# Graph attention layer followed by a top-2 routed mixture of experts

A Trainium2 kernel in raw Bass, and a series of changes to it. Each change is traced through the code, then its result is given.

The kernel normalises each graph, runs masked eight-head attention, adds the result to `x_all`, normalises again and routes every token to two experts. `run_steps` gives each compute engine the same software-pipelined sequence of steps, partly unrolled and partly in a `Fori` loop; at step t the engines work on graphs at different offsets, and routing goes by quads of four graphs. The Pool engine scatters token rows from `rows` into the DRAM tensor `slots` at the places in `slot_out`, while the Activation and Vector engines split the expert weights into `w12_hi` and `w12_lo`. `run_tiles` then runs the expert matmuls over tiles of 128 rows, the Pool engine scatters the products in its own loop, and the Vector engine adds each token's pair of rows. Counted semaphores alone order the engines, and several of them also make an engine wait for its own earlier instructions.

## The inputs

The reference program's inputs, by name, type and shape:

~~~text
x: float32 [64, 128, 128]
adj: float32 [64, 128, 128]
L0_gnn_Wq: float32 [128, 128]
L0_gnn_bq: float32 [128]
L0_gnn_Wk: float32 [128, 128]
L0_gnn_bk: float32 [128]
L0_gnn_Wv: float32 [128, 128]
L0_gnn_bv: float32 [128]
L0_gnn_Wo: float32 [128, 128]
L0_gnn_bo: float32 [128]
L0_ffn_gate_w: float32 [128, 16]
L0_ffn_gate_b: float32 [16]
L0_ffn_w1: float32 [16, 128, 256]
L0_ffn_w2: float32 [16, 128, 256]
L0_ffn_w3: float32 [16, 256, 128]
~~~

## The kernel

This version passes the check below. Parts that the changes do not touch are left out, as marked.

~~~python
from contextlib import ExitStack
import concourse.bass as bass
from concourse import mybir
F32 = mybir.dt.float32
F32R = mybir.dt.float32r
BF16 = mybir.dt.bfloat16
I32 = mybir.dt.int32
U32 = mybir.dt.uint32
ALU = mybir.AluOpType
ACT = mybir.ActivationFunctionType
AX = mybir.AxisListType
P = 128
EPS = 1e-5
NEG = -9000000000000000.0
QUAD = 4
def static(v):
    return isinstance(v, int)
def wait(eng, sem, count):
    if not static(count) or count > 0:
        eng.wait_ge(sem, count)
def graph_attention_moe(nc, x, adj, wq, bq, wk, bk, wv, bv, wo, bo, gate_w, gate_b, w1, w2, w3, out):
    G, N, D = x.shape
    E, _, HID = w1.shape
    HEADS = 8
    HD = D // HEADS
    assert N == P and D == P and HID == 2 * P and HD == 16 and G % QUAD == 0
    QSCALE = float(HD) ** -0.5
    TOKENS = G * N
    TOPK = 2
    REGION = TOKENS + P
    ROW = D + 2
    NT_MAX = TOPK * TOKENS // P + E - 1
    RING = 16
    NT = -(-NT_MAX // RING) * RING
    FILL_ROW = E * REGION
    UP, DOWN = 2 * HID, 2 * D
    CHUNK = 4
    PAIRS = 8
    LAG = 4
    TILE_LOOP = RING + LAG
    NCHUNK = G // CHUNK
    X_FIRST = min(3 * CHUNK, G)
    STATS, APPLY, XT, QKV = 5, 4, 3, 2
    T_FIRST = -STATS
    T_LOOP = 14
    T_LOOP_END = T_LOOP + (G - STATS - T_LOOP) // QUAD * QUAD
    T_LAST = G - QUAD + 13
    assert T_LOOP_END > T_LOOP
    PIECE = 128
    PIECES = E * UP // PIECE
    SPLIT_FIRST = T_LAST + 1 - PIECES
    assert E * UP == G * N and UP == 2 * DOWN and X_FIRST - 2 <= SPLIT_FIRST < T_LOOP and T_LOOP_END <= T_LAST
    xs = nc.dram_tensor("slots", (E * REGION + P, ROW), F32, kind="Internal").ap()
    ys = nc.dram_tensor("expert_rows", (TOPK * TOKENS, D), F32, kind="Internal").ap()
    with ExitStack() as ctx:
        def sb(name, shape, dt=F32):
            return ctx.enter_context(nc.sbuf_tensor(name, shape, dt))
        def sem(name):
            return ctx.enter_context(nc.semaphore(name))
        bank = [ctx.enter_context(nc.psum_tensor(f"bank{i}", [P, 512], F32)) for i in range(8)]
        score_bank, pt_bank, misc_bank = bank[0:4], bank[4:6], bank[6:8]
        with ExitStack() as first_use:
            adj_all = first_use.enter_context(nc.sbuf_tensor("adj_all", [P, G * N], F32))
            w12_sb = first_use.enter_context(nc.sbuf_tensor("w12_sb", [P, E * UP], F32))
# ... lines 65 to 138 left out
        def wait_apart(eng, semaphore, count):
            if static(count) and count <= 0:
                return
            eng.wait_ge(semaphore, count)
            eng.sem_inc(s["apart"], 1)
        def cols(tensor, g, width=D):
            return tensor[:, g * width:(g + 1) * width] if static(g) else tensor[:, bass.ds(g * width, width)]
        def kept_at(g):
            return x2n_kept[:, g % 16, :] if static(g) else x2n_kept[:, bass.ds(g % 16, 1), :].squeeze(1)
        def live(g):
            return not static(g) or 0 <= g < G
        def upto(count, most=G):
            return min(count, most) if static(count) else count
        def run_steps(eng, step):
            for t in range(T_FIRST, T_LOOP):
                step(t, t % QUAD)
            with eng.Fori(T_LOOP, T_LOOP_END - QUAD + 1, QUAD) as t:
                for k in range(QUAD):
                    step(t + k, (T_LOOP + k) % QUAD)
            for t in range(T_LOOP_END, T_LAST + 1):
                step(t, t % QUAD)
        def run_tiles(eng, tile_step):
            first, last = -2, NT + 3
            start = TILE_LOOP
            end = start + (NT - 2 - start) // RING * RING
            for t in range(first, start):
                tile_step(t, t % RING)
            with eng.Fori(start, end - RING + 1, RING) as t:
                for k in range(RING):
                    tile_step(t + k, (start + k) % RING)
            for t in range(end, last):
                tile_step(t, t % RING)
        def piece_of(t):
            i = t - SPLIT_FIRST
            if static(i):
                return slice(i * PIECE, (i + 1) * PIECE) if i >= 0 else None
            return bass.ds(i * PIECE, PIECE)
        SCATTER_STEPS = {3: (11, (0,)), 0: (12, (1,)), 1: (13, (2, 3)), 2: (0, ())}
        def quad_of(t, offset):
            if static(t):
                q = (t - offset) // QUAD
                return q if 0 <= q < G // QUAD else None
            return t
        def quad_count(t, offset, each=1):
            if static(t):
                return each * ((t - offset) // QUAD + 1)
            return (t - (offset - QUAD)) * each // QUAD if each % QUAD else (t - (offset - QUAD)) * (each // QUAD)
        block = ctx.enter_context(nc.Block())
        @block.sync
        def _(sp):
            x_v = x.rearrange("g n d -> n g d")
            adj_v = adj.rearrange("g n m -> n g m")
            xa = x_all[:, :].rearrange("p (g d) -> p g d", d=D)
            aa = adj_all[:, :].rearrange("p (g d) -> p g d", d=N)
            sp.dma_start(xa[:, 0:X_FIRST, :], x_v[:, 0:X_FIRST, :]).then_inc(s["x_first_loaded"], 16)
            for dst, src in ((wq_sb, wq), (wk_sb, wk), (wv_sb, wv), (wo_sb, wo), (gw_sb, gate_w)):
                sp.dma_start(dst[:, :], src).then_inc(s["small_loaded"], 16)
            for j, src in ((0, bq), (1, bk), (2, bv)):
                sp.dma_start(bqkv[:, j:j + 1], src.rearrange("(p a) -> p a", a=1)).then_inc(s["small_loaded"], 16)
            for dst, src in ((bo_bc, bo), (gb_bc, gate_b)):
                sp.dma_start(dst[:, :], src.rearrange("(a d) -> a d", a=1).to_broadcast([P, dst.shape[1]])
                             ).then_inc(s["small_loaded"], 16)
            sp.dma_start(aa[:, 0:X_FIRST, :], adj_v[:, 0:X_FIRST, :]).then_inc(s["adj_first_loaded"], 16)
            sp.dma_start(xa[:, X_FIRST:G, :], x_v[:, X_FIRST:G, :]).then_inc(s["x_rest_loaded"], 16)
            sp.dma_start(aa[:, X_FIRST:G, :], adj_v[:, X_FIRST:G, :]).then_inc(s["adj_rest_loaded"], 16)
            w12_v = w12_sb[:, :].rearrange("p (e n) -> p e n", e=E)
            sp.dma_start(w12_v[:, :, 0:HID], w1.rearrange("e d h -> d e h")).then_inc(s["experts_loaded"], 16)
            sp.dma_start(w12_v[:, :, HID:UP], w2.rearrange("e d h -> d e h")).then_inc(s["experts_loaded"], 16)
            w3_v = w3_sb[:, :].rearrange("p (e n) -> p e n", e=E)
            for c in range(2):
                sp.dma_start(w3_v[:, :, c * D:(c + 1) * D],
                             w3[:, c * P:(c + 1) * P, :].rearrange("e p o -> p e o")).then_inc(s["experts_loaded"], 16)
            sp.wait_ge(s["free_i_done"], 1)
            for e in range(E):
                first = sp.value_load(next_free_i[0:1, e:e + 1], min_val=e * REGION, max_val=e * REGION + TOKENS)
                sp.dma_start(xs[bass.ds(first, P), :], fill[:, :]).then_inc(s["regions_filled"], 16)
            sp.dma_start(xs[FILL_ROW:FILL_ROW + P, :], fill[:, :]).then_inc(s["regions_filled"], 16)
            for u in range(QUAD):
                sp.wait_ge(scattered[u], 16 * TOPK * (G // QUAD))
            sp.wait_ge(s["regions_filled"], 16 * (E + 1))
            sp.wait_ge(s["table_done"], 2)
            def load_tile(t, u, first_lap):
                if not first_lap:
                    wait_apart(sp, tile_scattered[u], t - u)
                row = sp.value_load(row_at[0:1, bass.ds(t, 1)], min_val=0, max_val=FILL_ROW)
                sp.dma_start(tile_in[:, u, :], xs[bass.ds(row, P), :]).then_inc(tile_loaded[u], 16)
            for t in range(RING):
                load_tile(t, t, True)
            with sp.Fori(RING, NT - RING + 1, RING) as t:
                for k in range(RING):
                    load_tile(t + k, k, False)
            for u in range(RING):
                sp.wait_ge(tile_scattered[u], 16 * (NT // RING))
            ys_v = ys[0:TOPK * TOKENS, :].rearrange("(c g p k) d -> c p g (k d)", g=CHUNK, p=P, k=TOPK)
            out_v = out.rearrange("(c g) n d -> c n g d", g=CHUNK)
            for c in range(min(PAIRS, NCHUNK)):
                sp.dma_start(pair_rows[:, c % PAIRS], ys_v[c]).then_inc(pair_loaded[c % PAIRS], 16)
            for c in range(NCHUNK):
                sp.wait_ge(s["out_done"], c + 1)
                if c + PAIRS < NCHUNK:
                    sp.dma_start(pair_rows[:, c % PAIRS], ys_v[c + PAIRS]).then_inc(pair_loaded[c % PAIRS], 16)
                sp.dma_start(out_v[c], xa[:, c * CHUNK:(c + 1) * CHUNK, :]).then_inc(s["sum_done"], 16)
            sp.wait_ge(s["sum_done"], 16 * NCHUNK)
        @block.gpsimd
        def _(pool):
# ... lines 244 to 259 left out
            g_.iota(dest[:, :, :], [[TOPK * P, QUAD], [1, TOPK]], base=0, channel_multiplier=TOPK,
                    allow_small_or_imprecise_dtypes=True).then_inc(s["const_zeroed"], 1)
            pool.wait_ge(s["const_zeroed"], 1)
            g_.affine_select(out=ident[:, :], in_=ident[:, :], compare_op=ALU.not_equal, fill=1.0, base=0,
                             pattern=[[-1, P]], channel_multiplier=1)
# ... lines 265 to 270 left out
            g_.affine_select(out=head_of[:, :], in_=head_of[:, :], compare_op=ALU.is_ge, fill=0.0, base=0,
                             pattern=[[-HD, HEADS]], channel_multiplier=1).then_inc(s["const_zeroed"], 1)
            pool.wait_ge(s["const_zeroed"], 2)
            g_.affine_select(out=head_of[:, :], in_=head_of[:, :], compare_op=ALU.is_ge, fill=0.0, base=HD - 1,
                             pattern=[[HD, HEADS]], channel_multiplier=-1).then_inc(s["const_made"], 1)
            pool.wait_ge(s["bias_done"], 1)
            def step(t, k):
                if live(t + STATS) or live(t - 2):
                    b = (k + 1) % 2
                    if live(t + STATS):
                        wait_apart(pool, s["mv1_done"], t + STATS + 1)
                    if live(t - 2):
                        wait_apart(pool, s["mv2_done"], t - 1)
                    g_.tensor_scalar(var_eps[:, b, :], mean_var[:, b, :, 1], EPS, None, ALU.add
                                     ).then_inc(s["eps_done"], 1)
                    wait_apart(pool, s["eps_done"], t - T_FIRST + 1)
                    g_.tensor_tensor(rstd[:, b, :], var_eps[:, b, :], neg_half[:, :], ALU.pow
                                     ).then_inc(s["rstd_done"], 1)
                g = t + XT
                if live(g):
                    pool.wait_ge(s["xn_done"], g + 1)
                    g_.tensor_tensor(cols(x_all, g), cols(x_all, g), bo_bc[:, :], ALU.add).then_inc(s["x_bo_done"], 1)
                offset, us = SCATTER_STEPS[k]
                if us and quad_of(t, offset) is not None:
                    if k == 3:
                        pool.wait_ge(s["gates_done"], quad_count(t, offset))
                        pool.wait_ge(s["slot_done"], quad_count(t, offset))
                    for u in us:
                        wait_apart(pool, scattered[u], quad_count(t, offset + QUAD, 16 * TOPK))
                        g = t - offset + u if static(t) else t + (u - offset)
                        g_.tensor_copy(rows[:, u, :, D], gates[:, u, :])
                        g_.tensor_copy(rows[:, u, :, D + 1].bitcast(I32), dest[:, u, :])
                        g_.tensor_copy(slot_out[:, u, :], slot[:, u, :]).then_inc(s["rows_made"], 1)
                        wait_apart(pool, s["rows_made"], g + 1)
                        g_.tensor_scalar(dest[:, u, :], dest[:, u, :], float(QUAD * P * TOPK), None, ALU.add
                                         ).then_inc(s["dest_done"], 1)
                        wait_apart(pool, s["row_data"], g + 1)
                        for c in range(TOPK):
                            g_.indirect_dma_start(
                                out=xs, out_offset=bass.IndirectOffsetOnAxis(ap=slot_out[:, u, c:c + 1], axis=0),
                                in_=rows[:, u, c, :], in_offset=None,
                                bounds_check=FILL_ROW - 1, oob_is_err=False).then_inc(scattered[u], 16)
                        wait_apart(pool, s["dest_done"], g + 1)
            run_steps(pool, step)
            def scatter_tile(t, u):
                wait_apart(pool, s["tile_out_done"], t + 1)
                g_.indirect_dma_start(
                    out=ys, out_offset=bass.IndirectOffsetOnAxis(ap=tile_in[:, u, D + 1:D + 2].bitcast(I32), axis=0),
                    in_=tile_out[:, u, :], in_offset=None,
                    bounds_check=TOPK * TOKENS - 1, oob_is_err=False).then_inc(tile_scattered[u], 16)
            with pool.Fori(0, NT - RING + 1, RING) as t:
                for u in range(RING):
                    scatter_tile(t + u, u)
        @block.vector
        def _(dve):
            v = nc.vector
            dve.wait_ge(s["const_made"], 1)
            v.memset(q_pairs[:, :, :, :], 0.0)
            v.tensor_reduce(parity[:, :], head_of[:, :].rearrange("p (j a) -> p a j", a=2), AX.X, ALU.add
# ... lines 330 to 337 left out
            dve.wait_ge(s["bias_psum"], 1)
            v.tensor_tensor(bo_bc[:, :], misc_bank[0][:, 0:D], bo_bc[:, :], ALU.add).then_inc(s["bias_done"], 1)
            dve.wait_ge(s["x_first_loaded"], 16)
            def mark_absent(first, last):
                v.tensor_scalar(no_edge[:, first * N:last * N], adj_all[:, first * N:last * N], 0.0, None, ALU.is_le
                                ).then_inc(s["mask_done"], 1)
            def route_top2(t):
                wait_apart(dve, s["logit_done"], t - 4)
                for u in range(QUAD):
                    v.max(top_val[:, u, :], logits[:, u, :]).then_inc(s["top_val_done"], 1)
                for u in range(QUAD):
                    wait_apart(dve, s["top_val_done"], t - 8 + u + 1)
                    v.max_index(top_idx[:, u, :], top_val[:, u, :], logits[:, u, :]).then_inc(s["top_idx_done"], 1)
                v.tensor_tensor(gap[:, :], top_val[:, :, 1], top_val[:, :, 0], ALU.subtract).then_inc(s["gap_done"], 1)
            def route_onehot(t):
                dve.wait_ge(s["top_idx_done"], t - 5)
                v.tensor_copy(top_f[:, :].rearrange("p (u c) -> p u c", c=TOPK), top_idx[:, :, 0:TOPK]
                              ).then_inc(s["top_f_done"], 1)
                dve.wait_ge(s["top_f_done"], quad_count(t, 9))
                v.tensor_tensor(onehot[:, :, :, :].rearrange("p u c e -> p (u c) e"),
                                expert_iota[:, :].unsqueeze(1).to_broadcast([P, QUAD * TOPK, E]),
                                top_f[:, :].unsqueeze(2).to_broadcast([P, QUAD * TOPK, E]), ALU.is_equal
                                ).then_inc(s["onehot_done"], 1)
                dve.wait_ge(s["onehot_done"], quad_count(t, 9))
                v.tensor_tensor(chosen[:, :, :], onehot[:, :, 0, :], onehot[:, :, 1, :], ALU.add
                                ).then_inc(s["chosen_done"], 1)
            def route_slots(t, misc):
                q = quad_count(t, 10)
                rank = misc[:, 256:256 + (QUAD + 1) * E].rearrange("p (u e) -> p u e", e=E)
                dve.wait_ge(s["rank_psum"], q)
                wait(dve, s["free_done"], quad_count(t, 10 + QUAD))
                v.tensor_tensor(place[:, :, :], rank[:, 0:QUAD, :],
                                next_free[:, :].unsqueeze(1).to_broadcast([P, QUAD, E]), ALU.add
                                ).then_inc(s["place_done"], 1)
                dve.wait_ge(s["place_done"], q)
                v.tensor_tensor(next_free[:, :], rank[:, QUAD, :], next_free[:, :], ALU.add).then_inc(s["free_done"], 1)
                for c in range(TOPK):
                    hot = v.tensor_tensor(place_hot[:, :, c, :], onehot[:, :, c, :], place[:, :, :], ALU.mult)
                hot.then_inc(s["place_hot_done"], 1)
                dve.wait_ge(s["place_hot_done"], q)
                wait(dve, s["rows_made"], (q - 1) * QUAD if static(q) else t - 10)
                with nc.allow_low_precision(reason="whole numbers below 2^24, exact in float32 and int32"):
                    v.tensor_reduce(slot[:, :, :].rearrange("p u c -> p (u c)"),
                                    place_hot[:, :, :, :].rearrange("p u c e -> p (u c) e"), AX.X, ALU.add
                                    ).then_inc(s["slot_done"], 1)
                dve.wait_ge(s["gap_exp_done"], q)
                v.tensor_scalar(gap_den[:, :], gap_exp[:, :], 1.0, None, ALU.add).then_inc(s["gap_den_done"], 1)
                dve.wait_ge(s["gap_den_done"], q)
                v.reciprocal(gates[:, :, 0], gap_den[:, :]).then_inc(s["gate1_done"], 1)
                dve.wait_ge(s["gate1_done"], q)
                v.tensor_tensor(gates[:, :, 1], gates[:, :, 0], gap_exp[:, :], ALU.mult).then_inc(s["gates_done"], 1)
            def split_lo(t):
                piece = piece_of(t)
                dve.wait_ge(s["w12_hi_done"], t - SPLIT_FIRST + 1)
                v.tensor_tensor(w12_lo[:, piece], w12_sb[:, piece], w12_hi[:, piece].bitcast(F32), ALU.subtract
                                ).then_inc(s["w12_lo_done"], 1)
            def step(t, k):
                m0, m1 = misc_bank[k % 2], misc_bank[(k + 1) % 2]
# ... lines 396 to 403 left out
                def row_max(h):
                    dve.wait_ge(s["score_psum"], 2 * t + h + 1)
                    v.tensor_reduce(neg_max[:, k % 2, 4 * h:4 * h + 4],
                                    score_bank[2 * (k % 2) + h][:, :].rearrange("p (a n) -> p a n", a=4),
                                    AX.X, ALU.max, negate=True).then_inc(s["max_done"], 1)
                if live(t):
                    row_max(0)
# ... lines 411 to 431 left out
                g = t - 2
                if live(g):
                    dve.wait_ge(s["wo_psum"], g + 1)
                    dve.wait_ge(s["x_bo_done"], g + 1)
                    v.tensor_tensor(cols(x_all, g), m0[:, 0:D], cols(x_all, g), ALU.add).then_inc(s["x2_done"], 1)
                g = t + STATS
                if live(g):
                    b = (k + STATS) % 2
                    v.bn_stats(stats[:, 0, :], cols(x_all, g)).then_inc(s["stats1_done"], 1)
                    wait_apart(dve, s["stats1_done"], g + 1)
                    v.bn_aggr(mean_var[:, b, 0, :], stats[:, 0, :]).then_inc(s["mv1_done"], 1)
                g = t - 2
                if live(g):
                    wait_apart(dve, s["x2_done"], g + 1)
                    v.bn_stats(stats[:, 1, :], cols(x_all, g)).then_inc(s["stats2_done"], 1)
                    wait_apart(dve, s["stats2_done"], g + 1)
                    v.bn_aggr(mean_var[:, (k + 1) % 2, 1, :], stats[:, 1, :]).then_inc(s["mv2_done"], 1)
                if live(t):
                    row_max(1)
                if k == 0 and quad_of(t, 8) is not None:
                    if quad_of(t, 12) is not None:
                        dve.wait_ge(s["gap_exp_done"], quad_count(t, 12))
                    route_top2(t)
                if k == 1 and quad_of(t, 9) is not None:
                    route_onehot(t)
                g = t - 4
                if live(g):
# ... lines 459 to 462 left out
                    if k == 2 and quad_of(t, 10) is not None:
                        dve.wait_ge(s["rank_psum"], quad_count(t, 10))
                    v.tensor_tensor(logits[:, k, :], m1[:, P:P + E], gb_bc[:, :], ALU.add).then_inc(s["logit_done"], 1)
                g = t - 3
                if live(g):
# ... lines 468 to 483 left out
                    b = (k + 1) % 2
                    dve.wait_ge(s["rstd_done"], t - T_FIRST + 1)
                    wait(dve, s["x2T_psum"], g - 3)
                    wait(dve, s["x2n_kept"], g - 3)
                    v.tensor_scalar(x2n[:, (k + 2) % 4, :], cols(x_all, g), mean_var[:, b, 1, 0:1], rstd[:, b, 1:2],
                                    ALU.subtract, ALU.mult).then_inc(s["x2n_done"], 1)
                if piece_of(t - 1) is not None:
                    split_lo(t - 1)
            run_steps(dve, step)
            split_lo(T_LAST)
            dve.wait_ge(s["free_done"], G // QUAD)
            v.tensor_copy(next_free_i[:, :], next_free[:, :]).then_inc(s["free_i_done"], 1)
            v.tensor_tensor(counts[:, :], next_free[:, :], region_base[:, :], ALU.subtract).then_inc(s["counts_done"], 1)
            dve.wait_ge(s["counts_psum"], 1)
            v.tensor_scalar(ntiles_a[:, :], misc_bank[0][0:E, 0:1], float(P - 1), None, ALU.add).then_inc(s["nt_a"], 1)
            dve.wait_ge(s["nt_a"], 1)
            v.tensor_scalar(ntiles_i[:, :], ntiles_a[:, :], P.bit_length() - 1, None, ALU.arith_shift_right
                            ).then_inc(s["nt_i"], 1)
            dve.wait_ge(s["nt_i"], 1)
# ... lines 503 to 512 left out
            v.tensor_scalar(expert_f[:, :], misc_bank[0][0:1, 0:NT], float(E - 1), None, ALU.min)
            v.tensor_tensor(row_f[:, :], misc_bank[1][0:1, 0:NT], tile_row0[:, :], ALU.add).then_inc(s["table_f"], 1)
            dve.wait_ge(s["table_f"], 1)
            v.tensor_scalar(w_at[:, :], expert_f[:, :], float(DOWN), None, ALU.mult).then_inc(s["table_done"], 1)
            v.tensor_scalar(row_at[:, :], row_f[:, :], float(FILL_ROW), None, ALU.min).then_inc(s["table_done"], 1)
            def tile_step(t, k):
                g = t + 1
                if not static(g) or 0 <= g < NT:
                    b = (k + 1) % 2
                    dve.wait_ge(s["tile_T_hi_done"], g + 1)
                    wait(dve, s["gemm1_psum"], g - 1)
                    v.tensor_tensor(tile_T_lo[:, b, :], bank[6 + b][:, 0:P], tile_T_hi[:, b, :].bitcast(F32),
                                    ALU.subtract).then_inc(s["tile_T_lo_done"], 1)
                if not static(t) or 0 <= t < NT:
                    b = k % 2
                    dve.wait_ge(s["silu_done"], t + 1)
                    wait(dve, s["hT_psum"], t - 1)
                    v.tensor_tensor(hidden[:, b, :], silu[:, b, :], bank[b][:, HID:2 * HID], ALU.mult
                                    ).then_inc(s["hidden_done"], 1)
                g = t - 1
                if not static(g) or 0 <= g < NT:
                    b = (k + 1) % 2
                    dve.wait_ge(s["hT_psum"], g + 1)
                    wait(dve, s["gemm2_psum"], g - 1)
                    v.tensor_copy(hiddenT[:, b, :], bank[2 + b][:, 0:HID]).then_inc(s["hT_done"], 1)
            run_tiles(dve, tile_step)
            for c in range(NCHUNK):
                xc = x_all[:, c * CHUNK * D:(c + 1) * CHUNK * D].rearrange("p (g d) -> p g d", d=D)
                dve.wait_ge(pair_loaded[c % PAIRS], 16 * (c // PAIRS + 1))
                v.tensor_tensor(pair_sum[:, c % 2], pair_rows[:, c % PAIRS, :, 0:D], pair_rows[:, c % PAIRS, :, D:2 * D],
                                ALU.add).then_inc(s["table_f"], 1)
                dve.wait_ge(s["table_f"], c + 2)
                v.tensor_tensor(xc, xc, pair_sum[:, c % 2], ALU.add).then_inc(s["out_done"], 1)
        @block.scalar
        def _(act):
            a = nc.scalar
            act.wait_ge(s["const_dve"], 1)
            def step(t, k):
                m0, m1 = misc_bank[k % 2], misc_bank[(k + 1) % 2]
                def exps(h):
                    act.wait_ge(s["max_done"], 2 * t + h + 1)
                    wait(act, s["pt_psum"], 2 * (t - 2) + h + 1)
                    for i in range(4):
                        head = 4 * h + i
                        ex = a.activation(probs[:, k % 2, head, :], score_bank[2 * (k % 2) + h][:, i * P:(i + 1) * P],
                                          ACT.Exp, bias=neg_max[:, k % 2, head:head + 1])
                    ex.then_inc(s["exp_done"], 1)
                g = t - 2
                if live(g):
                    act.wait_ge(s["oT_psum"], g + 1)
                    a.copy(o_T[:, :], m1[:, 0:P]).then_inc(s["oT_done"], 1)
                if live(t):
                    exps(0)
                g = t - 1
                if live(g):
                    act.wait_ge(s["pt_psum"], 2 * g + 2)
                    wait(act, s["pv_psum"], 2 * (g - 1) + 2)
                    a.copy(probsT[:, 4:8, :], pt_bank[1][:, :].rearrange("p (h n) -> p h n", h=4)
                           ).then_inc(s["pt1_done"], 1)
                g = t + XT
                if live(g):
                    act.wait_ge(s["xT_psum"], g + 1)
                    wait(act, s["qkv_psum"], g - 1)
                    a.copy(xnT[:, (k + XT) % 2, :], m1[:, 0:P]).then_inc(s["xnT_done"], 1)
                if live(t):
                    exps(1)
                g = t - 3
                if live(g):
                    act.wait_ge(s["x2n_done"], g + 1)
                    a.copy(kept_at(g), x2n[:, (k + 1) % 4, :]).then_inc(s["x2n_kept"], 1)
                offset, us = SCATTER_STEPS[k]
                if us and quad_of(t, offset) is not None:
                    for u in us:
                        g = t - offset + u if static(t) else t + (u - offset)
                        act.wait_ge(s["x2n_kept"], g + 1)
                        if not static(g) or g >= QUAD:
                            act.wait_ge(scattered[u], quad_count(t, offset + QUAD, 16 * TOPK))
                        a.copy(rows[:, u, :, 0:D], kept_at(g).unsqueeze(1).to_broadcast([P, TOPK, D])
                               ).then_inc(s["row_data"], 1)
                if k == 1 and quad_of(t, 9) is not None:
                    q = quad_count(t, 9)
                    act.wait_ge(s["gap_done"], q)
                    wait(act, s["gates_done"], quad_count(t, 9 + QUAD))
                    a.activation(gap_exp[:, :], gap[:, :], ACT.Exp).then_inc(s["gap_exp_done"], 1)
                piece = piece_of(t)
                if piece is not None:
                    if static(t) and t == SPLIT_FIRST:
                        act.wait_ge(s["experts_loaded"], 16 * 4)
                        act.wait_ge(s["mask_done"], 2)
                    a.copy(w12_hi[:, piece], w12_sb[:, piece]).then_inc(s["w12_hi_done"], 1)
                g = t + QKV
                if live(g):
                    b = (k + QKV) % 2
                    act.wait_ge(s["qkv_psum"], g + 1)
                    wait(act, s["score_psum"], 2 * (g - 2) + 2)
                    for par in range(2):
                        a.activation(k_parity[:, b, par, :], m1[:, P:2 * P], ACT.Identity,
                                     bias=bk_parity[:, par:par + 1], scale=parity[:, par:par + 1])
                    a.activation(qT[:, b, :], m1[:, 0:P], ACT.Identity, bias=bq_scaled[:, :], scale=QSCALE)
                    wait(act, s["pv_psum"], 2 * (g - 4) + 2)
                    a.copy(v_aug[:, (k + QKV) % 4, :, 0:HD], m1[:, 2 * P:3 * P].rearrange("p (h d) -> p h d", h=HEADS)
                           ).then_inc(s["qkv_done"], 1)
            run_steps(act, step)
            def tile_step(t, k):
                g = t + 1
                if not static(g) or 0 <= g < NT:
                    b = (k + 1) % 2
                    act.wait_ge(s["tile_T_psum"], g + 1)
                    wait(act, s["gemm1_psum"], g - 1)
                    a.copy(tile_T_hi[:, b, :], bank[6 + b][:, 0:P]).then_inc(s["tile_T_hi_done"], 1)
                if not static(t) or 0 <= t < NT:
                    b = k % 2
                    act.wait_ge(s["gemm1_psum"], t + 1)
                    wait(act, s["hidden_done"], t - 1)
                    a.activation(silu[:, b, :], bank[b][:, 0:HID], ACT.Silu).then_inc(s["silu_done"], 1)
                g = t - 3
                if not static(g) or 0 <= g < NT:
                    u = (k - 3) % RING
                    act.wait_ge(s["gemm2_psum"], g + 1)
                    if not static(g) or g >= RING:
                        act.wait_ge(tile_scattered[u], g - u)
                    a.activation(tile_out[:, u, :], bank[4 + (k + 1) % 2][:, 0:D], ACT.Copy,
                                 scale=tile_in[:, u, D:D + 1]).then_inc(s["tile_out_done"], 1)
            run_tiles(act, tile_step)
        @block.tensor
        def _(pe):
            mm, tr = nc.tensor.matmul, nc.tensor.transpose
            pe.wait_ge(s["const_dve"], 1)
            mm(misc_bank[0][:, 0:D], bv_cols[:, :], wo_sb[:, :], start=True, stop=True).then_inc(s["bias_psum"], 1)
            pe.wait_ge(s["bias_done"], 1)
            def step(t, k):
                m0, m1 = misc_bank[k % 2], misc_bank[(k + 1) % 2]
                def scores(h):
                    wait(pe, s["exp_done"], 2 * (t - 2) + h + 1)
                    at = score_bank[2 * (k % 2) + h]
                    mm(at[:, :].rearrange("p (a n) -> p a n", a=4), neg_ident[:, :],
                       cols(no_edge, t).unsqueeze(1).to_broadcast([P, 4, P]), start=True, stop=False)
                    for j in range(2):
                        last = mm(at[:, 2 * j * P:2 * (j + 1) * P], q_pairs[:, k % 2, 2 * h + j, :],
                                  k_parity[:, k % 2, :, :].rearrange("p a n -> p (a n)"), start=False, stop=(j == 1))
                    last.then_inc(s["score_psum"], 1)
                def transpose_probs(h):
                    g = t - 1
                    pe.wait_ge(s["exp_done"], 2 * g + h + 1)
                    wait(pe, s["pt1_done" if h else "pt0_done"], g)
                    for i in range(4):
                        last = tr(pt_bank[h][:, i * P:(i + 1) * P], probs[:, (k + 1) % 2, 4 * h + i, :], ident[:, :])
                    last.then_inc(s["pt_psum"], 1)
                def weigh_values(h):
                    g = t - 1
                    pe.wait_ge(s["pt1_done" if h else "pt0_done"], g + 1)
                    for head in range(4 * h, 4 * h + 4):
                        last = mm(m0[:, head * (HD + 1):(head + 1) * (HD + 1)], probsT[:, head, :],
                                  v_aug[:, (k + 3) % 4, head, :], start=True, stop=True)
                    last.then_inc(s["pv_psum"], 1)
                if live(t):
                    pe.wait_ge(s["q_spread"], t + 1)
                    if static(t):
                        pe.wait_ge(s["mask_done"], 1 if t < X_FIRST else 2)
                    scores(0)
                g = t - 2
# ... lines 674 to 711 left out
                if k == 2 and quad_of(t, 10) is not None:
                    pe.wait_ge(s["chosen_done"], quad_count(t, 10))
                    for u in range(QUAD + 1):
                        at = m1[:, 256 + u * E:256 + (u + 1) * E]
# ... lines 716 to 727 left out
                if live(g):
# ... lines 729 to 732 left out
                    if k == 2 and quad_of(t, 10) is not None:
                        pe.wait_ge(s["free_done"], quad_count(t, 10))
                    mm(m1[:, 0:P], wq_sb[:, :], xnT[:, b, :], start=True, stop=True)
                    mm(m1[:, P:2 * P], wk_sb[:, :], xnT[:, b, :], start=True, stop=True)
# ... lines 737 to 748 left out
            column_regs = [pe.alloc_register(f"columns{i}") for i in range(LAG + RING)]
            def load_columns(t):
                count = min(LAG + RING, NT - (t - LAG)) if static(t) else LAG + RING
                at = slice(t - LAG, t - LAG + count) if static(t) else bass.ds(t - LAG, count)
                pe.load(column_regs[0:count], w_at[0:1, at])
            def columns(i):
                return pe.snap(column_regs[i], min_val=0, max_val=(E - 1) * DOWN)
            def due(g):
                return not static(g) or 0 <= g < NT
            pe.wait_ge(s["w12_lo_done"], PIECES)
            def tile_step(t, k):
                i = (k - TILE_LOOP) % RING + LAG
                if static(t) and t < TILE_LOOP:
                    i = t
                    if t == 0:
                        load_columns(LAG)
                elif i == LAG:
                    load_columns(t)
                if due(t):
                    b = k % 2
                    col = columns(i)
                    pe.wait_ge(s["tile_T_hi_done"], t + 1)
                    wait(pe, s["hidden_done"], t - 1)
                    mm(bank[b][:, :], tile_T_hi[:, b, :], w12_hi[:, bass.ds(2 * col, UP)],
                       start=True, stop=False)
                    mm(bank[b][:, :], tile_T_hi[:, b, :], w12_lo[:, bass.ds(2 * col, UP)],
                       start=False, stop=False)
                    pe.wait_ge(s["tile_T_lo_done"], t + 1)
                    mm(bank[b][:, :], tile_T_lo[:, b, :], w12_hi[:, bass.ds(2 * col, UP)],
                       start=False, stop=True).then_inc(s["gemm1_psum"], 1)
                g = t - 3
                if due(g):
                    b, col = (k + 1) % 2, columns(i - 3)
                    pe.wait_ge(s["hT_done"], g + 1)
                    wait(pe, s["tile_out_done"], g - 1)
                    for c in range(2):
                        last = mm(bank[4 + b][:, 0:D], hiddenT[:, b, c * P:(c + 1) * P],
                                  w3_sb[:, bass.ds(col + c * D, D)], start=(c == 0), stop=(c == 1))
                    last.then_inc(s["gemm2_psum"], 1)
                g = t + 2
                if due(g):
                    b, u = k % 2, (k + 2) % RING
                    pe.wait_ge(tile_loaded[u], g + (RING - u))
                    wait(pe, s["tile_T_lo_done"], g - 1)
                    tr(bank[6 + b][:, 0:P], tile_in[:, u, 0:D], ident[:, :]).then_inc(s["tile_T_psum"], 1)
                g = t - 1
                if due(g):
                    b = (k + 1) % 2
                    pe.wait_ge(s["hidden_done"], g + 1)
                    wait(pe, s["hT_done"], g - 1)
                    for c in range(2):
                        last = tr(bank[2 + b][:, c * P:(c + 1) * P], hidden[:, b, c * P:(c + 1) * P], ident[:, :])
                    last.then_inc(s["hT_psum"], 1)
            run_tiles(pe, tile_step)
_INS = ["x", "adj", "L0_gnn_Wq", "L0_gnn_bq", "L0_gnn_Wk", "L0_gnn_bk", "L0_gnn_Wv", "L0_gnn_bv", "L0_gnn_Wo",
        "L0_gnn_bo", "L0_ffn_gate_w", "L0_ffn_gate_b", "L0_ffn_w1", "L0_ffn_w2", "L0_ffn_w3"]
def kernel(**inputs):
# ... lines 806 to 810 left out
    for name in _INS:
        a = np.ascontiguousarray(inputs[name])
        arrays[f"in_{name}"] = a
        args.append(nc.dram_tensor(f"in_{name}", a.shape, mybir.dt.from_np(a.dtype), kind="ExternalInput").ap())
    out = nc.dram_tensor("out", arrays["in_x"].shape, F32, kind="ExternalOutput").ap()
# ... lines 816 to 819 left out
~~~

## The check

Each version is built for the chip and then run in the instruction-level simulator with its race detector on. The run must end, and the outputs must be finite and agree with the reference within bounds. A version can fail by a data race (a PSUM bank conflict among them), a semaphore race, a deadlock, NaN or inf, wrong values, a read of memory that it has not written, or a refusal by the build. The simulator fills memory that was never written with NaN and refuses most reads of bytes that still belong to an earlier tile.

## Change 1, to the kernel above

~~~diff
--- before.py
+++ after.py
@@ -310,7 +310,6 @@
                                 out=xs, out_offset=bass.IndirectOffsetOnAxis(ap=slot_out[:, u, c:c + 1], axis=0),
                                 in_=rows[:, u, c, :], in_offset=None,
                                 bounds_check=FILL_ROW - 1, oob_is_err=False).then_inc(scattered[u], 16)
-                        wait_apart(pool, s["dest_done"], g + 1)
             run_steps(pool, step)
             def scatter_tile(t, u):
                 wait_apart(pool, s["tile_out_done"], t + 1)
~~~

The change removes the wait on `dest_done` that closed each graph's turn in the Pool engine's scatter loop. Two things are to be checked: whether the add into `dest[:, u, :]` has finished before the next quad's `tensor_copy` reads those bytes, and whether the remaining waits on `rows_made`, `row_data` and `scattered[u]` order every access to `rows` and `slot_out` around the indirect DMAs.

`dest[:, u, :]` is read by the copy into `rows[:, u, :, D + 1]` and then rewritten by the add, which still stands behind `wait_apart(pool, s["rows_made"], g + 1)`. Its next reader is the same u one quad later. Three other graphs take their turns between, and each turn waits for its own `rows_made`, raised by a Pool copy issued after that add. The Trainium skill's page "GPSIMD Engine Reference" says a core starts an instruction when its share of the one before is finished, so `rows_made` at g + 2 means that the add of graph g is done on all cores.

For quad m, counted from 0, the copies await `scattered[u]` at 32m, in the static form and as `(t - offset) * 8` in the loop. Each graph's two DMAs add 32, so all earlier reads of `rows[:, u]` and `slot_out[:, u]` are over. The Activation copy awaits the same count. The DMAs start after `rows_made` and `row_data` at g + 1, which cover both writers. The removed wait stood behind the DMAs and guarded none of these accesses.

Verdict: it passes the check.

Result: the version passed the check.

## Change 2, to the kernel above

~~~diff
--- before.py
+++ after.py
@@ -375,7 +375,7 @@
                     hot = v.tensor_tensor(place_hot[:, :, c, :], onehot[:, :, c, :], place[:, :, :], ALU.mult)
                 hot.then_inc(s["place_hot_done"], 1)
                 dve.wait_ge(s["place_hot_done"], q)
-                wait(dve, s["rows_made"], (q - 1) * QUAD if static(q) else t - 10)
+                wait(dve, s["rows_made"], quad_count(t, 10 + QUAD))
                 with nc.allow_low_precision(reason="whole numbers below 2^24, exact in float32 and int32"):
                     v.tensor_reduce(slot[:, :, :].rearrange("p u c -> p (u c)"),
                                     place_hot[:, :, :, :].rearrange("p u c e -> p (u c) e"), AX.X, ALU.add
~~~

The change replaces the count that the Vector engine awaits on `rows_made`, before it reduces into `slot`, by `quad_count(t, 10 + QUAD)`. Two things are to be checked: whether the new count is reached only after all four copies of `slot` into `slot_out` for the previous quad are done, and whether the static and looped forms of `quad_count` give the same count for the same step.

`rows_made` rises once per graph, on each `tensor_copy(slot_out[:, u, :], slot[:, u, :])`, so a finished quad adds 4. For quad m, counted from 0, `route_slots` runs at t = 10 + 4m. There `quad_count(t, 14)` is m, while the copies of the earlier quads bring the semaphore to 4m. At t = 14 the Vector engine awaits 1, which the copy for u = 0 in step 11 supplies. The copies for u = 2 and 3 are issued in step 13.

The two forms agree: static gives `(t - 14) // 4 + 1`, looped gives `(t - 10) // 4`, and both are m. The wrong unit is the same in each.

No other wait closes the gap. `rank_psum`, `free_done`, `place_done` and `place_hot_done` do not come from the Pool engine. The Vector wait on `rstd_done` in step 13 reaches only the `pow` at the head of Pool's step 13, which covers u = 1 of step 12 but no copy of step 13. So at t = 14 the `tensor_reduce` into `slot` can overwrite the entries of u = 2 while Pool still copies them, and tokens would go to another graph's places.

Verdict: it fails with a data race.

Result: the version failed with a data race.

~~~text
RaceCondition: Single-core race (core 0)
WRITE(slot) without proper synchronization with prior op READ(slot) which is Pool instruction #97, but this WRITE is only synchronized with Pool instructions through #93.
Prior Instruction I-1185 :  PL TensorCopy out=[dt.int32@slot_out_set+4:[[8, 128], [1, 2]]] in=[dt.int32@slot_set+4:[[8, 128], [1, 2]]]  update:S[rows_made]++1
Current Instruction I-2624 : DVE TensorReduce wait:S[rows_made]>=R[DVE_tmp_2614] out=[dt.int32@slot_set:[[8, 128], [1, 8]]] in=[dt.float32@place_hot_set:[[128, 128], [16, 8], [1, 16]]] op=AluOpType.add axis=AxisListType.X  update:S[slot_done]++1
~~~

## Change 3, on top of change 1

~~~diff
--- before.py
+++ after.py
@@ -46,10 +46,11 @@
     T_LOOP_END = T_LOOP + (G - STATS - T_LOOP) // QUAD * QUAD
     T_LAST = G - QUAD + 13
     assert T_LOOP_END > T_LOOP
-    PIECE = 128
-    PIECES = E * UP // PIECE
-    SPLIT_FIRST = T_LAST + 1 - PIECES
-    assert E * UP == G * N and UP == 2 * DOWN and X_FIRST - 2 <= SPLIT_FIRST < T_LOOP and T_LOOP_END <= T_LAST
+    PIECE = E * UP // 64
+    SPLIT_FIRST = X_FIRST - 2
+    SPLIT_STEPS = T_LOOP_END - SPLIT_FIRST + (E * UP - (T_LOOP_END - SPLIT_FIRST) * PIECE) // (2 * PIECE)
+    assert E * UP == G * N and UP == 2 * DOWN and SPLIT_FIRST < T_LOOP and SPLIT_FIRST + SPLIT_STEPS < T_LAST
+    assert (T_LOOP_END - SPLIT_FIRST) % 2 == 0
     xs = nc.dram_tensor("slots", (E * REGION + P, ROW), F32, kind="Internal").ap()
     ys = nc.dram_tensor("expert_rows", (TOPK * TOKENS, D), F32, kind="Internal").ap()
     with ExitStack() as ctx:
@@ -170,9 +171,11 @@
                 tile_step(t, t % RING)
         def piece_of(t):
             i = t - SPLIT_FIRST
-            if static(i):
-                return slice(i * PIECE, (i + 1) * PIECE) if i >= 0 else None
-            return bass.ds(i * PIECE, PIECE)
+            if not static(i):
+                return bass.ds(i * PIECE, PIECE)
+            late = max(t - T_LOOP_END, 0)
+            first = (i + late) * PIECE
+            return slice(first, first + (2 if t >= T_LOOP_END else 1) * PIECE) if 0 <= i < SPLIT_STEPS else None
         SCATTER_STEPS = {3: (11, (0,)), 0: (12, (1,)), 1: (13, (2, 3)), 2: (0, ())}
         def quad_of(t, offset):
             if static(t):
@@ -291,19 +294,22 @@
                     pool.wait_ge(s["xn_done"], g + 1)
                     g_.tensor_tensor(cols(x_all, g), cols(x_all, g), bo_bc[:, :], ALU.add).then_inc(s["x_bo_done"], 1)
                 offset, us = SCATTER_STEPS[k]
+                if k == 3 and quad_of(t, offset) is not None:
+                    q = quad_count(t, offset)
+                    pool.wait_ge(s["gates_done"], q)
+                    pool.wait_ge(s["slot_done"], q)
+                    for u in range(QUAD):
+                        wait_apart(pool, scattered[u], quad_count(t, offset + QUAD, 16 * TOPK))
+                    wait_apart(pool, s["dest_done"], quad_count(t, offset + QUAD))
+                    g_.tensor_copy(rows[:, :, :, D], gates[:, :, :])
+                    g_.tensor_copy(rows[:, :, :, D + 1].bitcast(I32), dest[:, :, :])
+                    g_.tensor_copy(slot_out[:, :, :], slot[:, :, :]).then_inc(s["rows_made"], 1)
+                    wait_apart(pool, s["rows_made"], q)
+                    g_.tensor_scalar(dest[:, :, :], dest[:, :, :], float(QUAD * P * TOPK), None, ALU.add
+                                     ).then_inc(s["dest_done"], 1)
                 if us and quad_of(t, offset) is not None:
-                    if k == 3:
-                        pool.wait_ge(s["gates_done"], quad_count(t, offset))
-                        pool.wait_ge(s["slot_done"], quad_count(t, offset))
                     for u in us:
-                        wait_apart(pool, scattered[u], quad_count(t, offset + QUAD, 16 * TOPK))
                         g = t - offset + u if static(t) else t + (u - offset)
-                        g_.tensor_copy(rows[:, u, :, D], gates[:, u, :])
-                        g_.tensor_copy(rows[:, u, :, D + 1].bitcast(I32), dest[:, u, :])
-                        g_.tensor_copy(slot_out[:, u, :], slot[:, u, :]).then_inc(s["rows_made"], 1)
-                        wait_apart(pool, s["rows_made"], g + 1)
-                        g_.tensor_scalar(dest[:, u, :], dest[:, u, :], float(QUAD * P * TOPK), None, ALU.add
-                                         ).then_inc(s["dest_done"], 1)
                         wait_apart(pool, s["row_data"], g + 1)
                         for c in range(TOPK):
                             g_.indirect_dma_start(
@@ -374,7 +380,7 @@
                     hot = v.tensor_tensor(place_hot[:, :, c, :], onehot[:, :, c, :], place[:, :, :], ALU.mult)
                 hot.then_inc(s["place_hot_done"], 1)
                 dve.wait_ge(s["place_hot_done"], q)
-                wait(dve, s["rows_made"], (q - 1) * QUAD if static(q) else t - 10)
+                wait(dve, s["rows_made"], quad_count(t, 10 + QUAD))
                 with nc.allow_low_precision(reason="whole numbers below 2^24, exact in float32 and int32"):
                     v.tensor_reduce(slot[:, :, :].rearrange("p u c -> p (u c)"),
                                     place_hot[:, :, :, :].rearrange("p u c e -> p (u c) e"), AX.X, ALU.add
@@ -489,7 +495,6 @@
                 if piece_of(t - 1) is not None:
                     split_lo(t - 1)
             run_steps(dve, step)
-            split_lo(T_LAST)
             dve.wait_ge(s["free_done"], G // QUAD)
             v.tensor_copy(next_free_i[:, :], next_free[:, :]).then_inc(s["free_i_done"], 1)
             v.tensor_tensor(counts[:, :], next_free[:, :], region_base[:, :], ALU.subtract).then_inc(s["counts_done"], 1)
@@ -632,6 +637,8 @@
                         act.wait_ge(tile_scattered[u], g - u)
                     a.activation(tile_out[:, u, :], bank[4 + (k + 1) % 2][:, 0:D], ACT.Copy,
                                  scale=tile_in[:, u, D:D + 1]).then_inc(s["tile_out_done"], 1)
+            act.wait_ge(s["gates_done"], G // QUAD)
+            a.activation(gap_exp[:, :], gap[:, :], ACT.Silu)
             run_tiles(act, tile_step)
         @block.tensor
         def _(pe):
@@ -754,7 +761,7 @@
                 return pe.snap(column_regs[i], min_val=0, max_val=(E - 1) * DOWN)
             def due(g):
                 return not static(g) or 0 <= g < NT
-            pe.wait_ge(s["w12_lo_done"], PIECES)
+            pe.wait_ge(s["w12_lo_done"], SPLIT_STEPS)
             def tile_step(t, k):
                 i = (k - TILE_LOOP) % RING + LAG
                 if static(t) and t < TILE_LOOP:
~~~

The change resizes and reschedules the `w12` split, prepares `rows`, `slot_out` and `dest` once per quad, and adds a Silu activation into `gap_exp` before the tile loop. Two things are to be checked: whether the slices of `piece_of` cover `w12_hi` and `w12_lo` completely within `SPLIT_STEPS` steps, and whether the per-quad counts of `rows_made`, `dest_done` and `scattered` order every reuse of those buffers.

The assert gives E * UP = 128G, so `PIECE` is 2G, and `T_LOOP_END` is G - 6. Take G = 64: pieces of 128 columns run from t = 10 to 57, i = 0 to 47, and end at column 6144. From t = 58 each slice is 256 wide and starts at `(i + late) * PIECE`: 6144, 6400, up to 7936 at t = 65. That is 48 + 8 = 56 = `SPLIT_STEPS` slices and 8192 columns, without gap. The Vector engine follows one step later, ending at t = 66, before `T_LAST` = 73, so `w12_lo_done` reaches the 56 that the tensor engine awaits.

For quad m, Pool awaits every `scattered[u]` at 32m and `dest_done` at m, and both forms of `quad_count` give these. All earlier DMAs and the previous add are therefore done before the copies. `rows_made` now rises once per quad; Pool awaits m + 1 before the add and the DMAs, and `route_slots` awaits m, which covers all earlier reads of `slot` and `gates`.

The Silu write into `gap_exp` waits for `gates_done` at G // QUAD, behind the last reader.

Verdict: it passes the check.

Result: the version passed the check.

## Change 4, on top of change 3

~~~diff
--- before.py
+++ after.py
@@ -211,11 +211,14 @@
             for c in range(2):
                 sp.dma_start(w3_v[:, :, c * D:(c + 1) * D],
                              w3[:, c * P:(c + 1) * P, :].rearrange("e p o -> p e o")).then_inc(s["experts_loaded"], 16)
+            sp.wait_ge(s["const_made"], 1)
+            sp.dma_start(xs[FILL_ROW:FILL_ROW + P, :], fill[:, :]).then_inc(s["regions_filled"], 16)
             sp.wait_ge(s["free_i_done"], 1)
+            behind = [sp.alloc_register(f"behind{e}") for e in range(E)]
+            sp.load(behind, next_free_i[0:1, 0:E])
             for e in range(E):
-                first = sp.value_load(next_free_i[0:1, e:e + 1], min_val=e * REGION, max_val=e * REGION + TOKENS)
+                first = sp.snap(behind[e], min_val=e * REGION, max_val=e * REGION + TOKENS)
                 sp.dma_start(xs[bass.ds(first, P), :], fill[:, :]).then_inc(s["regions_filled"], 16)
-            sp.dma_start(xs[FILL_ROW:FILL_ROW + P, :], fill[:, :]).then_inc(s["regions_filled"], 16)
             for u in range(QUAD):
                 sp.wait_ge(scattered[u], 16 * TOPK * (G // QUAD))
             sp.wait_ge(s["regions_filled"], 16 * (E + 1))
@@ -637,7 +640,6 @@
                         act.wait_ge(tile_scattered[u], g - u)
                     a.activation(tile_out[:, u, :], bank[4 + (k + 1) % 2][:, 0:D], ACT.Copy,
                                  scale=tile_in[:, u, D:D + 1]).then_inc(s["tile_out_done"], 1)
-            act.wait_ge(s["gates_done"], G // QUAD)
             a.activation(gap_exp[:, :], gap[:, :], ACT.Silu)
             run_tiles(act, tile_step)
         @block.tensor
~~~

The change issues the `FILL_ROW` fill after `const_made`, loads all region ends into `behind` registers at once, and removes the `gates_done` wait before the Silu activation into `gap_exp`. Two things are to be checked: whether `fill` is completely written once `const_made` reaches 1, and whether the Vector engine's last reads of `gap_exp` are ordered before that activation writes it.

`const_made` is raised by the `affine_select` on `head_of` that ends Pool's printed constant sequence, and the new `FILL_ROW` DMA waits for it. No printed line writes `fill`, so this place is not settled here; what decides is the other one. The load into `behind` still stands after `free_i_done`.

`gap_exp` has two Vector readers per quad, both in `route_slots`: the add into `gap_den` and the multiply into `gates[:, :, 1]`, which raises `gates_done`. For the last quad that is step G + 6. The Activation engine's last wait on `gates_done` stands before its Exp in step G + 5 and counts `quad_count(t, 13)` = G / 4 - 1, one quad short.

In steps G + 6 to G + 9 the Activation engine awaits only its own `x2n_kept` and `scattered[u]` at 32 * (G / 4 - 1), which again stops at the quad before. It then reaches the Silu activation with nothing to hold it. The write into `gap_exp` is unordered against the last quad's multiply, and the gates of the last four graphs can be computed from Silu values.

Verdict: it fails with a data race.

Result: the version failed with a data race.

~~~text
RaceCondition: Single-core race (core 0)
WRITE(gap_exp) without proper synchronization with prior op READ(gap_exp) which is DVE instruction #1538, but this WRITE is only synchronized with DVE instructions through #1527.
Prior Instruction I-3090 : DVE TensorTensor wait:S[gate1_done]>=16 out=[dt.float32@gates_set+1:[[8, 128], [2, 4]]] in=[dt.float32@gates_set:[[8, 128], [2, 4]], dt.float32@gap_exp_set:[[4, 128], [1, 4]]] op=AluOpType.mult  update:S[gates_done]++1
Current Instruction I-4611 : ACT Activation out=[dt.float32@gap_exp_set:[[4, 128], [1, 4]]] in=[dt.float32@gap_set:[[4, 128], [1, 4]], 0, 1, 0] func=ActivationFunctionType.Silu 
~~~

## Change 5, to the kernel above

~~~diff
--- before.py
+++ after.py
@@ -438,12 +438,14 @@
                 if live(g):
                     b = (k + STATS) % 2
                     v.bn_stats(stats[:, 0, :], cols(x_all, g)).then_inc(s["stats1_done"], 1)
+                if live(t - 2):
+                    wait_apart(dve, s["x2_done"], t - 1)
+                    v.bn_stats(stats[:, 1, :], cols(x_all, t - 2)).then_inc(s["stats2_done"], 1)
+                if live(g):
                     wait_apart(dve, s["stats1_done"], g + 1)
                     v.bn_aggr(mean_var[:, b, 0, :], stats[:, 0, :]).then_inc(s["mv1_done"], 1)
                 g = t - 2
                 if live(g):
-                    wait_apart(dve, s["x2_done"], g + 1)
-                    v.bn_stats(stats[:, 1, :], cols(x_all, g)).then_inc(s["stats2_done"], 1)
                     wait_apart(dve, s["stats2_done"], g + 1)
                     v.bn_aggr(mean_var[:, (k + 1) % 2, 1, :], stats[:, 1, :]).then_inc(s["mv2_done"], 1)
                 if live(t):
~~~

The change moves the second `bn_stats`, with its wait on `x2_done`, ahead of the first `bn_aggr` in the Vector engine's step. Two things are to be checked: whether each `bn_aggr` still waits for the `bn_stats` that fills its half of `stats`, and whether the wait for `t - 1` on `x2_done` covers the write of the `x_all` columns that the moved `bn_stats` reads.

At step t the first `bn_stats` fills `stats[:, 0, :]` for graph t + 5, and its `bn_aggr` still awaits `stats1_done` at g + 1 = t + 6; `g` and `b` are unchanged between the two blocks. The moved `bn_stats` fills `stats[:, 1, :]` for graph t - 2, and its `bn_aggr` awaits `stats2_done` at t - 1. Each semaphore rises once per graph, so each aggregate has its own half.

Reuse in the next step holds too. Before `eps_done` and `rstd_done` of step t, Pool awaits `mv1_done` at t + 6 and `mv2_done` at t - 1, raised by the two aggregates. From step 2 on, where graph t - 2 is live, the Vector engine awaits `rstd_done` at `t - T_FIRST + 1` before it writes `x2n`, so both halves have been read before step t + 1. Before step 2 the order of the Vector instructions is unchanged.

`x2_done` rises once per graph on the add into `cols(x_all, g)` with g = t - 2, higher up in the same step. Its count after graph t - 2 is t - 1, exactly the awaited number, so the read follows the finished write. The add is issued ahead of the wait on the same queue, so the wait closes no circle.

Verdict: it passes the check.

Result: the version passed the check.
